# A change to a kernel

A Trainium2 kernel in raw Bass. Each change is traced through the code before it is run; then its result is given, and at the end why.

## The inputs

From the reference program:

~~~python
kernel_name = 'mk_flamingo_gated_d1_seqx_r4_95a286'
~~~

The reference program's inputs, by name, type and shape:

~~~text
x: float32 [8, 512, 256]
ctx_1024: float32 [8, 512, 256]
g_xattn: float32 [1]
g_ffn: float32 [1]
L0_xattn_Wq: float32 [256, 256]
L0_xattn_bq: float32 [256]
L0_xattn_Wk: float32 [256, 256]
L0_xattn_bk: float32 [256]
L0_xattn_Wv: float32 [256, 256]
L0_xattn_bv: float32 [256]
L0_xattn_Wo: float32 [256, 256]
L0_xattn_bo: float32 [256]
L0_ffn_clip_x: float32 [1]
L0_ffn_clip_down: float32 [1]
L0_ffn_w_gate: float32 [704, 256]
L0_ffn_w_up: float32 [704, 256]
L0_ffn_w_down: float32 [256, 704]
~~~

## The kernel

This version passes the check below. Parts that the changes do not touch are left out, as marked.

~~~python
from contextlib import ExitStack
import numpy as np
import concourse.bass as bass
from concourse import mybir
F32 = mybir.dt.float32
BF16 = mybir.dt.bfloat16
ALU = mybir.AluOpType
ACT = mybir.ActivationFunctionType
AX = mybir.AxisListType
B, S, D = 8, 512, 256
H, HD = 16, 16
INNER = 704
P = 128
NT = B * S // P
TPB = S // P
KC = D // P
HPU = 4
UPB = H // HPU
NU = B * UPB
TERMS_Q = (0, 0, 0, 1, 1, 2)
TERMS_K = (0, 1, 2, 0, 1, 0)
NTERM = len(TERMS_Q)
ROWS = NTERM * HD
MROWS = 2
EPS = 1e-5
QMAX = 127.0
MAGIC = 12582912.0
SCALE = HD ** -0.5
NI = INNER // P
REST = INNER - NI * P
NIC = NI + 1
NROW = 2 * NIC + KC * NIC * P // D
PAIRS = NT // 8
SLOTS = 2 * NI + 1
DMA = 16
def over_batches(eng, body, count, peel_last):
    body(0)
    with eng.Fori(1, count - 1 if peel_last else count) as b:
        body(b)
    if peel_last:
        body(count - 1)
def wait_if(eng, sem, value):
    if not isinstance(value, int) or value > 0:
        eng.wait_ge(sem, value)
def is_first(b):
    return isinstance(b, int) and b == 0
def beyond_second(b):
    return not isinstance(b, int) or b >= 2
def is_last(b):
    return isinstance(b, int) and b == B - 1
def build(nc, a, scratch, out_dram):
    top = ExitStack()
    with top:
        def sb(stack, name, shape, dt=F32):
            return stack.enter_context(nc.sbuf_tensor(name, shape, dt))
        def ps(stack, name, shape, dt=F32):
            return stack.enter_context(nc.psum_tensor(name, shape, dt))
        def sem(name):
            return top.enter_context(nc.semaphore(name))
        X = sb(top, "X", [P, NT, D])
        V = sb(top, "V", [P, NT, D])
# ... lines 62 to 72 left out
        wf = sb(top, "wf", [P, NROW, D])
# ... lines 74 to 79 left out
        WD = NROW - KC
# ... lines 81 to 85 left out
        LN_CONST = (0.5, 0.25, 1.0 / D, EPS, -0.5)
# ... lines 87 to 92 left out
        LN_STEPS = 9
# ... lines 94 to 114 left out
        def ln_power(eng, k, b):
            eng.wait_ge(ln_step[k], LN_STEPS * (b + 1))
            nc.gpsimd.tensor_tensor(rstd[:, bass.ds(TPB * b, TPB)], ln_tmp[k][7][:], ln_const[:, 4, :], ALU.pow).then_inc(ln_ready[k], 1)
# ... lines 118 to 127 left out
        NLOAD = 2 * NTERM * DMA
        def load_unit(sp, b, g, which=(0, 1)):
            both = ((k6[g], TERMS_K, 2), (q6[g], TERMS_Q, 0))
            for dst, terms, c0 in (both[w] for w in which):
                for t, n in enumerate(terms):
                    src = scratch[n, c0 + g // 2, (g % 2) * 64:(g % 2) * 64 + 64, bass.ds(b * S, S)]
                    sp.dma_start(dst[t * HD:(t + 1) * HD, :, :], src.rearrange("(h d) t -> d h t", d=HD)).then_inc(unit_in[g], DMA)
# ... lines 135 to 186 left out
        NSTORE = 3 * DMA
        def lag(b, i, n):
            return TPB * b + (i - n)
        def tiles(eng, step, lags):
            def body(b):
                for i in range(TPB):
                    step(TPB * b + i, i, False)
            over_batches(eng, body, B, False)
            for i in range(lags):
                step(NT + i, i, True)
        def behind(T, n):
            return not isinstance(T, int) or T >= n
        CONSTS = 6
# ... lines 200 to 204 left out
                def store(b, hf):
                    wait_if(sp, lo_ready, TPB * b + 2 * hf + 2)
                    for n in range(3):
                        sp.dma_start(scr_v[n, :, :, bass.ds(b * S + hf * 2 * P, 2 * P)], parts[hf][n][:]).then_inc(stored[hf], DMA)
                def body(b, unit=None):
                    for hf in range(2):
                        if not is_first(b):
                            sp.wait_ge(v_ready, TPB * (b - 1) + 2 * hf + 2)
                            sp.dma_start(ctx[hf][:], ctx_v[:, :, bass.ds(b * S + hf * 2 * P, 2 * P)]).then_inc(ctx_in[hf], DMA)
                            store(b - 1, hf)
                        if unit is not None:
                            load_unit(sp, 0, unit, (hf,))
                x_v = a["x"].rearrange("(t p) d -> p t d", p=P)
                def load_x(i, lo, hi):
                    sp.dma_start(X[:, lo:hi, :], x_v[:, lo:hi, :]).then_inc(x_in[i], DMA)
# ... lines 220 to 287 left out
                def body(b):
                    for i in range(TPB):
                        step(TPB * b + i, b, i, False)
# ... lines 291 to 318 left out
                def body(b):
                    for i in range(TPB):
                        step(TPB * b + i, b, i, 0)
# ... lines 322 to 358 left out
                def statistics(b, i):
                    for t in (2 * i, 2 * i + 1):
                        nc.vector.bn_stats(stats[:, bass.ds(TPB * b + t, 1), :].rearrange("p o s -> p (o s)"),
                                           X[:, bass.ds(TPB * b + t, 1), :].rearrange("p o d -> p (o d)")).then_inc(stats_ready[0], 1)
# ... lines 363 to 417 left out
                def step(T, i, tail):
                    if behind(T, 1) and tail < 2:
                        q = (i - 1) % 2
                        pool.wait_ge(rot_ready, T)
                        if behind(T, 3):
                            pool.wait_ge(qkT_ready, T - 2)
                        nc.gpsimd.tensor_tensor(qk[q][:], rc[q][:], rs[q][:], ALU.add).then_inc(roped, 1)
                    if behind(T, 2):
                        j = (i - 2) % TPB
                        pool.wait_ge(mid_ready, T - 1)
                        nc.gpsimd.tensor_tensor(parts[j // 2][2][:, :, (j % 2) * P:(j % 2 + 1) * P], r1[i % 2][:],
                                                parts[j // 2][1][:, :, (j % 2) * P:(j % 2 + 1) * P], ALU.subtract).then_inc(lo_ready, 1)
                def body(b):
                    for i in range(TPB):
                        step(TPB * b + i, i, 0)
                        if i == 2 and not is_last(b):
                            ln_power(pool, 0, b + 1)
# ... lines 435 to 502 left out
        def bank(i):
            return i % 3 if i < 15 else 1
        def wait_bank_read(eng, read, u, i):
            n = 16 * u + i
            back = {0: 4, 1: 2, 2: 4, 15: 2}.get(i, 3)
            if not isinstance(n, int) or n >= back:
                eng.wait_ge(read, n - back + 1)
        NWT = 5
        mx_bf = [m[:].bitcast(BF16).rearrange("p (n q) -> p n q", q=P) for m in mx_ps]
        tail_ps = [mx_ps[1][:], mx_ps[2][:]]
        def is_tail(b):
            return isinstance(b, int) and b == B
        with nc.Block() as block:
            @block.sync
            def _(sp):
                def max_rows(n, g):
                    sp.wait_ge(mrow_ready, n + 1)
                    for i in range(MROWS):
                        sp.dma_start(q6[g][ROWS + i:ROWS + i + 1, :, :].rearrange("o h (t p) -> o (h t) p", p=P),
                                     mrow[g % 2][i * HPU * TPB:(i + 1) * HPU * TPB, :]).then_inc(mrow_in[g], DMA)
                def body(b):
                    for g in range(UPB):
                        u = UPB * b + g
                        nb, ng = (b + 1, g - 1) if g else (b, 3)
                        if not (is_last(b) and g):
                            if not (is_first(b) and g == 0):
                                sp.wait_ge(st_ready, 16 * u)
                            load_unit(sp, nb, ng)
                        if not (is_last(b) and g == 3):
                            max_rows(u + 1, (g + 1) % UPB)
# ... lines 533 to 539 left out
                def max_taken(b, g):
                    pe.wait_ge(mrow_ready, UPB * b + g + 2)
                def scores(b, g, kt, h):
                    u, i = UPB * b + g, HPU * kt + h
                    wait_bank_read(pe, exp_done, u, i)
                    nc.tensor.matmul(st_ps[bank(i)][:], k6[g][:, h, kt * P:(kt + 1) * P], q6[g][:, h, :], start=True, stop=True).then_inc(st_ready, 1)
                def query_scores(b, g, h, qt):
                    i = TPB * h + qt
                    wait_bank_read(pe, mx_read, UPB * b + g, i)
                    nc.tensor.matmul(mx_ps[bank(i)][:], q6[g][0:ROWS, h, qt * P:(qt + 1) * P], k6[g][0:ROWS, h, :],
                                     start=True, stop=True).then_inc(mx_ready, 1)
                def weigh(b, g, kt):
                    u = UPB * b + g
                    pe.wait_ge(exp_done, 16 * u + HPU * (kt + 1))
                    if kt == 0:
                        pe.wait_ge(v_unit, u + 1)
                        if not (is_first(b) and g == 0):
                            pe.wait_ge(oT_ready, u)
                    for h in range(HPU):
                        last = nc.tensor.matmul(pv_ps[32 * h:32 * h + 32, :], v_u[g % 2][:, kt, h, :], prob[kt % 2][:, h, :],
                                                start=(kt == 0), stop=(kt == TPB - 1))
                    last.then_inc(pv_done, 1)
                def max_transpose(b, g):
                    u = UPB * b + g
                    pe.wait_ge(msplit_ready, u + 2)
                    if is_first(b) and g < 2:
                        wait_if(pe, mrow_ready, u + 1)
                    else:
                        pe.wait_ge(attn_ready, u - 1)
                    nc.tensor.transpose(misc_ps[0:2 * HPU * TPB, 0:P // 2].bitcast(BF16),
                                        msplit[(g + 1) % 2][:].rearrange("p n c -> p (n c)"), identb[:]).then_inc(maxT_ready, 1)
                jobs = [wfq[:, w * NIC + i, c * P:(c + 1) * P] for w in range(2) for c in range(KC) for i in range(NIC)]
                jobs += [wdq[:, c, i * P:(i + 1) * P] for i in range(NIC) for c in range(KC)]
                def weight_transpose(n):
                    pe.wait_ge(w_int, 1)
                    pe.wait_ge(mx_read, 16 * NU)
                    wait_if(pe, wT_kept, n - 1)
                    for i, src in enumerate(jobs[8 * n:8 * n + 8]):
                        last = nc.tensor.transpose(mx_bf[n % 2][:, i, :], src, identb[:])
                    last.then_inc(wT_ready, 1)
                def down_scales():
                    pe.wait_ge(diag_ready, KC)
                    pe.wait_ge(wT_kept, 4)
                    for c in range(KC):
                        last = nc.tensor.matmul(mx_ps[1][:, c * P:(c + 1) * P], onesf[:], diag[:, c, :], start=True, stop=True, skip_group_check=True)
                    last.then_inc(ds_ready, 1)
# ... lines 586 to 682 left out
                def exps(b, g, kt, hs):
                    s = TPB * (UPB * b + g) + kt
                    for h in hs:
                        act.wait_ge(st_ready, HPU * s + h + 1)
                        if h == 0 and not (is_first(b) and g == 0 and kt < 2):
                            act.wait_ge(pv_done, s - 1)
                        nc.scalar.activation(prob[kt % 2][:, h, :], st_ps[bank(HPU * kt + h)][:], ACT.Exp, scale=SCALE).then_inc(exp_done, 1)
                def take_max(b, g):
                    act.wait_ge(maxT_ready, UPB * b + g + 2)
                    nc.scalar.activation(mrow[(g + 1) % 2][:], misc_ps[0:2 * HPU * TPB, 0:P // 2].bitcast(BF16), ACT.Copy).then_inc(mrow_ready, 1)
                def take_out(b, g):
                    u = UPB * b + g
                    act.wait_ge(pv_done, TPB * u)
                    if not (is_first(b) and g <= 1):
                        act.wait_ge(outT_ready, u - 1)
                    nc.scalar.activation(oT[:], pv_ps[:], ACT.Copy).then_inc(oT_ready, 1)
                def take_attn(b, hf):
                    act.wait_ge(atT_ready, 2 * (b - 1) + hf + 1)
                    src = mx_ps[0] if is_tail(b) and hf else misc_ps
                    nc.scalar.activation(attnT[:, hf].rearrange("p t c q -> p (t c q)"), src[:], ACT.Copy).then_inc(attnT_ready, 1)
                def body(b):
                    for g in range(UPB):
                        for kt in range(TPB):
                            if kt == 1 and not (is_first(b) and g == 0):
                                take_out(b, g)
                            exps(b, g, kt, (0, 1))
                            if kt == 1 and not (is_last(b) and g == 3):
                                take_max(b, g)
                            if kt >= 2 and g == 1 and not is_first(b):
                                take_attn(b, kt - 2)
                            exps(b, g, kt, (2, 3))
                take_max(0, -1)
                over_batches(act, body, B, True)
                take_out(B, 0)
                for hf in range(2):
                    take_attn(B, hf)
            @block.vector
            def _(dve):
                def maxima(b, g, h, qts):
                    for qt in qts:
                        n = 16 * (UPB * b + g) + 4 * h + qt
                        dve.wait_ge(mx_ready, n + 1)
                        nc.vector.tensor_reduce(negm[g % 2][:, h * TPB + qt:h * TPB + qt + 1], mx_ps[bank(TPB * h + qt)][:], op=ALU.max,
                                                axis=AX.X, negate=True).then_inc(mx_read, 1)
                def normalise(b, g):
                    n = UPB * b + g - 1
                    dve.wait_ge(outT_ready, n)
                    src = misc_ps[:].rearrange("p (t h e) -> p t h e", t=TPB, h=HPU)
                    nc.vector.reciprocal(recip[:], src[:, :, :, HD]).then_inc(recip_ready, 1)
                    dve.wait_ge(recip_ready, n)
                    og = (g - 2) % UPB
                    dst = attn[:, :, og * HPU * HD:(og + 1) * HPU * HD].rearrange("p t (h d) -> p t h d", d=HD)
                    nc.vector.tensor_tensor(dst, src[:, :, :, 0:HD], recip[:].unsqueeze(3).broadcast_to([P, TPB, HPU, HD]), ALU.mult)\
                        .then_inc(attn_ready, 1)
                def residual(b, hf):
                    dve.wait_ge(wo_ready, 2 * (b - 1) + hf + 1)
                    dve.wait_ge(xb_ready, b)
                    xt = X[:, bass.ds(TPB * (b - 1) + 2 * hf, 2), :]
                    src = tail_ps[hf] if is_tail(b) else misc_ps[:]
                    nc.vector.tensor_tensor(xt, src.rearrange("p (t d) -> p t d", t=2), xt, ALU.add).then_inc(x1_ready, 1)
                def x1_statistics(b, hf):
                    dve.wait_ge(x1_ready, 2 * (b - 1) + hf + 1)
                    for t in range(2):
                        T = TPB * (b - 1) + 2 * hf + t
                        nc.vector.bn_stats(stats[:, bass.ds(T, 1), :].rearrange("p o s -> p (o s)"),
                                           X[:, bass.ds(T, 1), :].rearrange("p o d -> p (o d)")).then_inc(stats_ready[1], 1)
                def x1_normalise(b):
                    dve.wait_ge(ln_ready[1], b + 1)
                    for t in range(TPB):
                        T = TPB * b + t
                        nc.vector.tensor_scalar(V[:, bass.ds(T, 1), :].rearrange("p o d -> p (o d)"), X[:, bass.ds(T, 1), :].rearrange("p o d -> p (o d)"),
                                                mean[:, bass.ds(T, 1)], rstd[:, bass.ds(T, 1)], ALU.subtract, ALU.mult).then_inc(xn_done, 1)
                def x1_largest(b):
                    dve.wait_ge(xn_done, TPB * (b + 1))
                    nc.vector.tensor_reduce(xmax[:, bass.ds(b, 1)], V[:, bass.ds(TPB * b, TPB), :], op=ALU.max, axis=AX.XY, apply_absolute_value=True)
                def body(b):
                    for g in range(UPB):
                        mb, mg = (b, g + 2) if g < 2 else (b + 1, g - 2)
                        ahead = not (is_last(b) and g >= 2)
                        for kt in range(TPB):
                            if ahead:
                                maxima(mb, mg, kt, (0, 1))
                            if kt == 0 and not (is_first(b) and g < 2):
                                normalise(b, g)
                            if kt == 2 and g >= 2 and not is_first(b):
                                residual(b, g - 2)
                            if ahead:
                                maxima(mb, mg, kt, (2, 3))
                            if kt == 3 and g >= 2 and not is_first(b):
                                x1_statistics(b, g - 2)
                            if g == 1 and kt == 2 and beyond_second(b):
                                x1_largest(b - 2)
                            if is_last(b) and g >= 2 and 4 * (g - 2) + kt < NWT:
                                keep_weights(4 * (g - 2) + kt)
                            if is_last(b) and g == 3 and kt == 1:
                                dve.wait_ge(ds_ready, 1)
                                nc.vector.tensor_scalar(dscale[:], mx_ps[1][:, 0:D], tanhg[:, 1:2], None, ALU.mult).then_inc(ds_read, 1)
                pieces = [(wgT[:].rearrange("p c (i q) -> p (c i) q", q=P), 0, 12), (wuT[:].rearrange("p c (i q) -> p (c i) q", q=P), 12, 24),
                          (wdT[:].rearrange("p i (c q) -> p (i c) q", q=P), 24, 36)]
                def keep_weights(n):
                    dve.wait_ge(wT_ready, n + 1)
                    for dst, lo, hi in pieces:
                        s0, s1 = max(lo, 8 * n), min(hi, 8 * n + 8)
                        if s0 < s1:
                            last = nc.vector.tensor_copy(dst[:, s0 - lo:s1 - lo, :], mx_bf[n % 2][:, s0 - 8 * n:s1 - 8 * n, :])
                    last.then_inc(wT_kept, 1)
                for c in range(KC):
                    nc.vector.tensor_scalar(bv_rep[:, c, :], onesf[:], bv_col[:, c:c + 1], None, ALU.mult).then_inc(bv_ready, 1)
                nc.vector.tensor_scalar(woT[:], wo_raw[:], tanhg[:, 0:1], None, ALU.mult).then_inc(bv_ready, 1)
                for h in range(HPU):
                    maxima(0, 0, h, range(TPB))
                dve.wait_ge(wobv_ready, 1)
                nc.vector.tensor_tensor(bo_b[:], misc_ps[:, 0:D], bo_raw[:], ALU.add).then_inc(bo_ready, 1)
                for h in range(HPU):
                    maxima(0, 1, h, range(TPB))
                dve.wait_ge(bo_ready, 1)
                nc.vector.tensor_scalar(bo_b[:], bo_b[:], tanhg[:, 0:1], None, ALU.mult).then_inc(bo_ready, 1)
                for c in range(KC):
                    nc.vector.tensor_scalar(diag[:, c, :], ident[:], wscale[:, WD + c:WD + c + 1], None, ALU.mult).then_inc(diag_ready, 1)
                body(0)
                body(1)
                with dve.Fori(2, B - 1) as b:
                    body(b)
                body(B - 1)
                normalise(B, 0)
                normalise(B, 1)
                x1_normalise(B - 2)
                x1_largest(B - 2)
                for hf in range(2):
                    residual(B, hf)
                    x1_statistics(B, hf)
                x1_normalise(B - 1)
                x1_largest(B - 1)
            @block.gpsimd
            def _(pool):
                for i in range(2):
                    nc.gpsimd.memset(v_u[i][:, :, :, HD:32], 0.0).then_inc(v_blank, 1)
                pool.wait_ge(v_blank, 2)
                for i in range(2):
                    nc.gpsimd.memset(v_u[i][:, :, :, HD:HD + 1], 1.0).then_inc(v_blank, 1)
                def split_max(b, g):
                    u = UPB * b + g
                    pool.wait_ge(mx_read, 16 * u + 16)
                    if not (is_first(b) and g < 2):
                        pool.wait_ge(maxT_ready, u - 1)
                    nc.gpsimd.tensor_tensor(msplit[g % 2][:, 0, :], negm[g % 2][:], onesf[:, 0:HPU * TPB], ALU.mult).then_inc(msplit_step, 1)
                    pool.wait_ge(msplit_step, u + 1)
                    nc.gpsimd.tensor_tensor(msplit[g % 2][:, 1, :], negm[g % 2][:], msplit[g % 2][:, 0, :], ALU.subtract).then_inc(msplit_ready, 1)
                def unit_values(b, g):
                    u = UPB * b + g
                    if not (is_first(b) and g < 2):
                        pool.wait_ge(pv_done, TPB * (u - 1))
                    src = V[:, bass.ds(TPB * b, TPB), g * HPU * HD:(g + 1) * HPU * HD].rearrange("p t (h d) -> p t h d", d=HD)
                    nc.gpsimd.tensor_copy(v_u[g % 2][:, :, :, 0:HD], src).then_inc(v_unit, 1)
                def body(b):
                    for g in range(UPB):
                        if not (is_last(b) and g == 3):
                            nb, ng = (b, g + 1) if g < 3 else (b + 1, 0)
                            split_max(nb, ng)
                            unit_values(nb, ng)
                        if g == 0 and beyond_second(b):
                            ln_moments(nc.gpsimd, pool, 1, b - 2)
                            ln_power(pool, 1, b - 2)
                            x1_normalise(b - 2)
                        if g == 2:
                            for t in range(TPB):
                                xt = X[:, bass.ds(TPB * b + t, 1), :].rearrange("p o d -> p (o d)")
                                last = nc.gpsimd.tensor_tensor(xt, xt, bo_b[:], ALU.add)
                            last.then_inc(xb_ready, 1)
                def x1_normalise(b):
                    pool.wait_ge(ln_ready[1], b + 1)
                    tiles = bass.ds(TPB * b, TPB)
                    m, s = (v[:, tiles].unsqueeze(2).broadcast_to([P, TPB, D]) for v in (mean, rstd))
                    nc.gpsimd.tensor_tensor(V[:, tiles, :], X[:, tiles, :], m, ALU.subtract).then_inc(xn_step, 1)
                    pool.wait_ge(xn_step, b + 1)
                    nc.gpsimd.tensor_tensor(V[:, tiles, :], V[:, tiles, :], s, ALU.mult).then_inc(xn_done, TPB)
                pool.wait_ge(v_blank, 4)
                unit_values(0, 0)
                split_max(0, 0)
                for i in range(2 * NIC):
                    nc.gpsimd.tensor_scalar(wf[:, i, :], wf[:, i, :], winv[:, i:i + 1], MAGIC, ALU.mult, ALU.add)
                for c in range(KC):
                    last = nc.gpsimd.tensor_scalar(wd[:, c, :], wd[:, c, :], winv[:, WD + c:WD + c + 1], MAGIC, ALU.mult, ALU.add)
                last.then_inc(w_step, 1)
                pool.wait_ge(w_step, KC + 2)
                nc.gpsimd.tensor_scalar(wfq[:], wf[:], -MAGIC, 1.0, ALU.add, ALU.mult).then_inc(w_int, 1)
                pool.wait_ge(bo_ready, 2)
                body(0)
                body(1)
                with pool.Fori(2, B - 1) as b:
                    body(b)
                body(B - 1)
                for b in (B - 2, B - 1):
                    ln_moments(nc.gpsimd, pool, 1, b)
                    ln_power(pool, 1, b)
        psB.close()
        stB.close()
        mid.close()
        hmax = sb(top, "hmax", [P, PAIRS * SLOTS])
        amax = sb(top, "amax", [P, 2])
        gmax = sb(top, "gmax", [P, 2])
        ascale = sb(top, "ascale", [P, 2])
        ainv = sb(top, "ainv", [P, 2])
        gscale = sb(top, "gscale", [P, 2 * NIC])
        hst = sb(top, "hst", [P, PAIRS * SLOTS, 512])
        stD = ExitStack()
        wf_flat = wf[:].rearrange("p r n -> p (r n)")
        sil = [wf_flat[:, 512 * i:512 * (i + 1)] for i in range(3)]
        upb = [wf_flat[:, 512 * (3 + i):512 * (4 + i)] for i in range(2)]
        xq = [sb(stD, f"xq{i}", [P, 4, D], BF16) for i in range(2)]
        xqT = [sb(stD, f"xqT{i}", [P, KC, 512], BF16) for i in range(2)]
        psD = ExitStack()
        g_ps = [ps(psD, f"g_ps{i}", [P, 512]) for i in range(3)]
        u_ps = [ps(psD, f"u_ps{i}", [P, 512]) for i in range(3)]
        xqT_ps = ps(psD, "xqT_ps", [P, KC, 512], BF16)
        amax_ready = sem("amax_ready")
        gmax_ready = sem("gmax_ready")
        ascale_step = sem("ascale_step")
        ascale_ready = sem("ascale_ready")
        xs_ready = sem("xs_ready")
        xr_ready = sem("xr_ready")
        xq_ready = sem("xq_ready")
        xqT_ready = sem("xqT_ready")
        xqT_kept = sem("xqT_kept")
        gu_ready = sem("gu_ready")
        sil_ready = sem("sil_ready")
        upb_ready = sem("upb_ready")
        hv_ready = sem("hv_ready")
        hg_ready = sem("hg_ready")
        hmax_ready = sem("hmax_ready")
        SLOT = [(0, c) for c in range(NI)] + [(None, NI)] + [(1, c) for c in range(NI)]
        BY_POOL = (1, 4, 7, 9)
        NPOOL = len(BY_POOL)
        NDVE = SLOTS - NPOOL
        def before(p, s, n):
            return (p, s - n) if s >= n else (p - 1, s - n + SLOTS)
        def ring_user(p, s):
            return before(p, s, 3 if s >= SLOTS % 3 else 2)
        def wait_product(eng, p, s):
            if s in BY_POOL:
                eng.wait_ge(hg_ready, NPOOL * p + BY_POOL.index(s) + 1)
            else:
                eng.wait_ge(hv_ready, NDVE * p + sum(t not in BY_POOL for t in range(s + 1)))
        def no_slot(p):
            return isinstance(p, int) and p < 0
        def over_pairs(eng, body, peel_last=False):
            body(0)
            with eng.Fori(1, PAIRS - 1 if peel_last else PAIRS) as p:
                body(p)
            if peel_last:
                body(PAIRS - 1)
        def last_pair(p):
            return isinstance(p, int) and p == PAIRS - 1
        with nc.Block() as block:
            @block.tensor
            def _(pe):
                def transpose_chunk(p, k):
                    n = 2 * p + k
                    pe.wait_ge(xq_ready, n + 1)
                    wait_if(pe, xqT_kept, n)
                    for kc in range(KC):
                        for t in range(4):
                            last = nc.tensor.transpose(xqT_ps[:, kc, t * P:(t + 1) * P], xq[k][:, t, kc * P:(kc + 1) * P], identb[:])
                    last.then_inc(xqT_ready, 1)
                def body(p):
                    for s, (ck, c) in enumerate(SLOT):
                        if s == 0:
                            pe.wait_ge(xqT_kept, 2 * p + 1)
                        if s == NI:
                            pe.wait_ge(xqT_kept, 2 * p + 2)
                        up, us = ring_user(p, s)
                        if not no_slot(up):
                            pe.wait_ge(sil_ready, SLOTS * up + us + 1)
                            if us in BY_POOL:
                                pe.wait_ge(upb_ready, NPOOL * up + BY_POOL.index(us) + 1)
                            else:
                                wait_product(pe, up, us)
                        r = s % 3
                        for dst, w in ((g_ps[r], wgT), (u_ps[r], wuT)):
                            if ck is None:
                                for k in range(2):
                                    lo = NI * P + k * REST
                                    for kc in range(KC):
                                        last = nc.tensor.matmul(dst[k * REST:(k + 1) * REST, :], w[:, kc, lo:lo + REST], xqT[k][:, kc, :],
                                                                start=(kc == 0), stop=(kc == KC - 1))
                            else:
                                for kc in range(KC):
                                    last = nc.tensor.matmul(dst[:], w[:, kc, c * P:(c + 1) * P], xqT[ck][:, kc, :],
                                                            start=(kc == 0), stop=(kc == KC - 1))
                        last.then_inc(gu_ready, 1)
                        if s == 1:
                            transpose_chunk(p, 1)
                        if s == 7 and not last_pair(p):
                            transpose_chunk(p + 1, 0)
                transpose_chunk(0, 0)
                over_pairs(pe, body, True)
            @block.scalar
            def _(act):
                def scale_chunk(p, k):
                    x = V[:, bass.ds(8 * p + 4 * k, 4), :]
                    nc.scalar.activation(x, x, ACT.Copy, bias=MAGIC, scale=ainv[:, 0:1]).then_inc(xs_ready, 1)
                def keep_chunk(p, k):
                    act.wait_ge(xqT_ready, 2 * p + k + 1)
                    nc.scalar.activation(xqT[k][:], xqT_ps[:], ACT.Copy).then_inc(xqT_kept, 1)
                def body(p):
                    for s, (ck, c) in enumerate(SLOT):
                        act.wait_ge(gu_ready, SLOTS * p + s + 1)
                        up, us = ring_user(p, s)
                        if not no_slot(up):
                            wait_product(act, up, us)
                        nc.scalar.activation(sil[s % 3], g_ps[s % 3][:], ACT.Silu, scale=gscale[:, c:c + 1]).then_inc(sil_ready, 1)
                        if s in BY_POOL:
                            j = BY_POOL.index(s)
                            if not (isinstance(p, int) and p == 0 and j < 2):
                                act.wait_ge(hg_ready, NPOOL * p + j - 1)
                            nc.scalar.activation(upb[j % 2], u_ps[s % 3][:], ACT.Copy, scale=gscale[:, NIC + c:NIC + c + 1]).then_inc(upb_ready, 1)
                        if s == 1:
                            keep_chunk(p, 1)
                        if not last_pair(p):
                            if s == 0:
                                scale_chunk(p + 1, 0)
                            if s == 6:
                                scale_chunk(p + 1, 1)
                            if s == 7:
                                keep_chunk(p + 1, 0)
                act.wait_ge(ascale_ready, 1)
                for k in range(2):
                    scale_chunk(0, k)
                keep_chunk(0, 0)
                over_pairs(act, body, True)
            @block.vector
            def _(dve):
                def clip_above(p, k):
                    n = 2 * p + k
                    dve.wait_ge(xs_ready, n + 1)
                    if not (isinstance(p, int) and p == 0):
                        dve.wait_ge(xqT_ready, n - 1)
                    nc.vector.tensor_scalar(xq[k][:], V[:, bass.ds(8 * p + 4 * k, 4), :], MAGIC, QMAX, ALU.subtract, ALU.min)\
                        .then_inc(xr_ready, 1)
                def clip_below(p, k):
                    dve.wait_ge(xr_ready, 2 * p + k + 1)
                    nc.vector.tensor_scalar(xq[k][:], xq[k][:], -QMAX - 1.0, None, ALU.max).then_inc(xq_ready, 1)
                def largest(p, s):
                    n = SLOTS * p + s
                    wait_product(dve, p, s)
                    nc.vector.tensor_reduce(hmax[:, bass.ds(n, 1)], hst[:, bass.ds(n, 1), :].rearrange("p o t -> p (o t)"), op=ALU.max,
                                            axis=AX.X, apply_absolute_value=True).then_inc(hmax_ready, 1)
                PREPARE = ((2, clip_above, 0), (3, clip_below, 0), (8, clip_above, 1), (9, clip_below, 1))
                def body(p):
                    for s, (ck, c) in enumerate(SLOT):
                        if s not in BY_POOL:
                            n = SLOTS * p + s
                            dve.wait_ge(sil_ready, n + 1)
                            nc.vector.scalar_tensor_tensor(hst[:, bass.ds(n, 1), :].rearrange("p o t -> p (o t)"), u_ps[s % 3][:],
                                                           gscale[:, NIC + c:NIC + c + 1], sil[s % 3], ALU.mult, ALU.mult).then_inc(hv_ready, 1)
                        if not last_pair(p):
                            for at, clip, k in PREPARE:
                                if s == at:
                                    clip(p + 1, k)
                        bp, bs = before(p, s, 3)
                        if not no_slot(bp):
                            largest(bp, bs)
                nc.vector.tensor_reduce(amax[:, 0:1], xmax[:], op=ALU.max, axis=AX.X).then_inc(amax_ready, 1)
                dve.wait_ge(gmax_ready, 1)
                nc.vector.tensor_scalar(ascale[:, 0:1], gmax[:, 0:1], clips[:, 0:1], None, ALU.mult).then_inc(ascale_step, 1)
                dve.wait_ge(ascale_step, 1)
                nc.vector.tensor_scalar(gscale[:], wscale[:, 0:2 * NIC], ascale[:, 0:1], None, ALU.mult)
                nc.vector.reciprocal(ainv[:, 0:1], ascale[:, 0:1]).then_inc(ascale_ready, 1)
                for k in range(2):
                    clip_above(0, k)
                    clip_below(0, k)
                over_pairs(dve, body, True)
                for s in range(SLOTS - 3, SLOTS):
                    largest(PAIRS - 1, s)
                dve.wait_ge(hmax_ready, PAIRS * SLOTS)
                nc.vector.tensor_reduce(amax[:, 1:2], hmax[:], op=ALU.max, axis=AX.X).then_inc(amax_ready, 1)
            @block.gpsimd
            def _(pool):
                def body(p):
                    for s in range(SLOTS):
                        if s in BY_POOL:
                            j = BY_POOL.index(s)
                            pool.wait_ge(upb_ready, NPOOL * p + j + 1)
                            nc.gpsimd.tensor_tensor(hst[:, bass.ds(SLOTS * p + s, 1), :].rearrange("p o t -> p (o t)"), upb[j % 2], sil[s % 3],
                                                    ALU.mult).then_inc(hg_ready, 1)
                pool.wait_ge(amax_ready, 1)
                nc.gpsimd.partition_all_reduce(gmax[:, 0:1], amax[:, 0:1], P, bass.bass_isa.ReduceOp.max).then_inc(gmax_ready, 1)
                over_pairs(pool, body, True)
                pool.wait_ge(amax_ready, 2)
                nc.gpsimd.partition_all_reduce(gmax[:, 1:2], amax[:, 1:2], P, bass.bass_isa.ReduceOp.max)
        psD.close()
        stD.close()
        stE = ExitStack()
        v_flat = V[:].rearrange("p t d -> p (t d)")
        hq_even = sb(stE, "hq_even", [P, SLOTS, 512], BF16)
        hq = [hq_even[:], v_flat[:, 2048:2048 + SLOTS * 256].bitcast(BF16).rearrange("p (s n) -> p s n", n=512)]
        y1 = [v_flat[:, 512 * i:512 * (i + 1)].rearrange("p (t d) -> p t d", t=2) for i in range(2)]
        y2 = [v_flat[:, 512 * (2 + i):512 * (3 + i)].rearrange("p (t d) -> p t d", t=2) for i in range(2)]
        psE = ExitStack()
        y_ps = [ps(psE, f"y_ps{i}", [P, 2, D]) for i in range(4)]
        e_step = sem("e_step")
        e_scaled = sem("e_scaled")
        hs_ready = sem("hs_ready")
        hr_ready = sem("hr_ready")
        hq_ready = sem("hq_ready")
        GROUPS = [(s, min(s + 2, SLOTS)) for s in range(0, SLOTS, 2)]
        NG = len(GROUPS)
        def group_of(s):
            return next(j for j, (lo, hi) in enumerate(GROUPS) if s < hi)
        y_ready = sem("y_ready")
        y1_ready = sem("y1_ready")
        y2_ready = sem("y2_ready")
        out_done = [sem(f"out_done{i}") for i in range(2)]
        def over_pairs_2(eng, body):
            body(0, 0)
            body(1, 1)
            with eng.Fori(1, PAIRS // 2) as pp:
                for odd in range(2):
                    body(2 * pp + odd, odd)
        with nc.Block() as block:
            @block.vector
            def _(dve):
                nc.vector.tensor_scalar(ascale[:, 1:2], gmax[:, 1:2], clips[:, 1:2], None, ALU.mult).then_inc(e_step, 1)
                dve.wait_ge(e_step, 1)
                nc.vector.reciprocal(ainv[:, 1:2], ascale[:, 1:2]).then_inc(e_scaled, 1)
                nc.vector.tensor_scalar(dscale[:], dscale[:], ascale[:, 1:2], None, ALU.mult).then_inc(e_step, 1)
                dve.wait_ge(e_step, 2)
                def scale_out(p, m):
                    n = 4 * p + m
                    dve.wait_ge(y_ready, n + 1)
                    if not (isinstance(p, int) and p == 0 and m < 2):
                        dve.wait_ge(y2_ready, n - 1)
                    nc.vector.tensor_tensor(y1[m % 2], y_ps[m][:], dscale[:].unsqueeze(1).broadcast_to([P, 2, D]), ALU.mult).then_inc(y1_ready, 1)
                def clip_above(p, odd, j):
                    lo, hi = GROUPS[j]
                    dve.wait_ge(hs_ready, NG * p + j + 1)
                    if not (isinstance(p, int) and p < 2):
                        dve.wait_ge(y_ready, 4 * (p - 2) + (2 if hi <= NI else 4))
                    nc.vector.tensor_scalar(hq[odd][:, lo:hi, :], hst[:, bass.ds(SLOTS * p + lo, hi - lo), :], MAGIC, QMAX, ALU.subtract, ALU.min)\
                        .then_inc(hr_ready, 1)
                def clip_below(p, odd, j):
                    lo, hi = GROUPS[j]
                    dve.wait_ge(hr_ready, NG * p + j + 1)
                    nc.vector.tensor_scalar(hq[odd][:, lo:hi, :], hq[odd][:, lo:hi, :], -QMAX - 1.0, None, ALU.max).then_inc(hq_ready, 1)
                def body(p, odd):
                    first = isinstance(p, int) and p == 0
                    for j in range(NG):
                        clip_above(p, odd, j)
                        if j:
                            clip_below(p, odd, j - 1)
                        if not first and j < 2:
                            scale_out(p - 1, 2 + j)
                        if j >= NG - 2:
                            scale_out(p, j - (NG - 2))
                    clip_below(p, odd, NG - 1)
# ... lines 1138 to 1141 left out
            def _(act):
                def body(p):
                    for lo, hi in GROUPS:
                        h = hst[:, bass.ds(SLOTS * p + lo, hi - lo), :]
                        nc.scalar.activation(h, h, ACT.Copy, bias=MAGIC, scale=ainv[:, 1:2]).then_inc(hs_ready, 1)
                act.wait_ge(e_scaled, 1)
                over_pairs(act, body)
# ... lines 1149 to 1173 left out
                def add_residual(p, m):
                    n = 4 * p + m
                    pool.wait_ge(y1_ready, n + 1)
                    if not (isinstance(p, int) and p == 0 and m < 2):
                        pool.wait_ge(out_done[m % 2], DMA * (2 * p + m // 2))
                    nc.gpsimd.tensor_tensor(y2[m % 2], y1[m % 2], X[:, bass.ds(8 * p + 2 * m, 2), :], ALU.add).then_inc(y2_ready, 1)
                def body(p):
                    if not (isinstance(p, int) and p == 0):
                        for m in (2, 3):
                            add_residual(p - 1, m)
                    for m in (0, 1):
                        add_residual(p, m)
# ... lines 1186 to 1189 left out
            def _(sp):
                out_v = out_dram.rearrange("(t p) d -> p t d", p=P)
                def body(p):
                    for m in range(4):
                        sp.wait_ge(y2_ready, 4 * p + m + 1)
                        sp.dma_start(out_v[:, bass.ds(8 * p + 2 * m, 2), :], y2[m % 2]).then_inc(out_done[m % 2], DMA)
                over_pairs(sp, body)
                for i in range(2):
                    sp.wait_ge(out_done[i], 2 * PAIRS * DMA)
        psE.close()
        stE.close()
def rope_table():
    inv = (np.float32(1.0) / np.power(np.float32(10000.0), np.arange(0, HD, 2, dtype=np.float32) / np.float32(HD))).astype(np.float32)
    freq = np.arange(S, dtype=np.float32)[:, None] * inv[None, :]
    emb = np.concatenate([freq, freq], axis=-1)
    sign = np.concatenate([-np.ones(HD // 2), np.ones(HD // 2)]).astype(np.float32)
    return np.concatenate([np.cos(emb), np.sin(emb) * sign], axis=-1).astype(np.float32)
def kernel(x, ctx_1024, g_xattn, g_ffn, L0_xattn_Wq, L0_xattn_bq, L0_xattn_Wk, L0_xattn_bk, L0_xattn_Wv, L0_xattn_bv,
# ... lines 1208 to 1220 left out
    for name, value in flat.items():
        value = np.ascontiguousarray(value)
        arrays[f"in_{name}"] = value
        aps[name] = nc.dram_tensor(f"in_{name}", value.shape, mybir.dt.from_np(value.dtype), kind="ExternalInput").ap()
    scratch = nc.dram_tensor("qk_parts", (3, 4, P, B * S), BF16, kind="Internal").ap()
    out = nc.dram_tensor("out", (B * S, D), F32, kind="ExternalOutput").ap()
# ... lines 1227 to 1230 left out
~~~

## The check

Each version is built for the chip and then run in the instruction-level simulator with its race detector on. The run must end, and the outputs must be finite and agree with the reference within bounds. A version can fail by a data race, a semaphore race, a deadlock, NaN or inf, wrong values, a read of memory that it has not written, or a refusal by the build. The simulator fills memory that was never written with NaN and refuses most reads of bytes that still belong to an earlier tile.

## Change 1, to the kernel above

~~~diff
--- before.py
+++ after.py
@@ -911,7 +911,7 @@
         hg_ready = sem("hg_ready")
         hmax_ready = sem("hmax_ready")
         SLOT = [(0, c) for c in range(NI)] + [(None, NI)] + [(1, c) for c in range(NI)]
-        BY_POOL = (1, 4, 7, 9)
+        BY_POOL = (1, 3, 6, 8)
         NPOOL = len(BY_POOL)
         NDVE = SLOTS - NPOOL
         def before(p, s, n):
~~~

### Trace

1. The diff has one hunk. `BY_POOL` goes from `(1, 4, 7, 9)` to `(1, 3, 6, 8)`. It touches which slots the Pool multiplies into `hst`, the order of `hv_ready`, `hg_ready` and `upb_ready`, the rings `sil[0..2]`, `upb[0..1]`, `g_ps` and `u_ps`, and every call of `wait_product`. `NPOOL` stays 4 and `NDVE` stays 7. No shape changes.

2. Constants: NI = 704 // 128 = 5, SLOTS = 11, PAIRS = 32 // 8 = 4. SLOT 0 to 4 is chunk 0, slot 5 is the shared rest, and 6 to 10 is chunk 1. DVE slots become 0, 2, 4, 5, 7, 9, 10. The sum in `wait_product` gives 1, 2, 3, 4, 5, 6, 7 for them, which matches the increments per pair. Pool slots give 1 to 4. Counting is consistent.

3. Could the new order deadlock? `largest(bp, bs)` runs three slots late: at s=6 it waits for Pool slot 3, at s=9 for slot 6, and at s=0 of the next pair for slot 8. Each needs only `upb_ready` from an ACT step already reachable. ACT at slot 6 waits for product 3, and Pool product 3 needs the ACT copy of slot 3. No cycle appears.

4. The `upb` ring: ACT waits `hg_ready >= NPOOL * p + j - 1` before writing `upb[j % 2]`. For p=0, j=2 (slot 6) that is 1, the product of slot 1, last reader of `upb[0]`. For p=1, j=0 it is 3, the product of slot 6. For p=1, j=1 it is 4, the product of slot 8. The ring is closed by that line.

5. The `sil` and PSUM rings inside a pair use `s % 3`. `ring_user` for s=3 gives 0, s=4 gives 1 (Pool), s=6 gives 3 (Pool), s=9 gives 6 (Pool), and s=10 gives 7. All name the true previous user, so the branch on `us in BY_POOL` waits on the right semaphore.

6. Across the pair edge `ring_user` is `before(p, s, 3 if s >= SLOTS % 3 else 2)`, with SLOTS % 3 = 2. For s=0 it gives (p-1, 9), ring 0, correct. For s=1 it gives (p-1, 10), ring 1, correct. For s=2, n=3 and s < n, so it gives (p-1, 2-3+11) = (p-1, 10). Slot 10 sits in ring 1, while the true previous user of ring 2 is slot 8 (8 % 3 = 2). Does waiting for slot 10 cover slot 8?

7. With the former tuple, slots 8 and 10 were both DVE slots on one counter, so `hv_ready` for slot 10 implied slot 8's product. Now slot 8 is the Pool's, its product increments `hg_ready`, and slot 10 is still DVE's. For p=1, s=2 ACT waits `hv_ready >= 7*0 + 7 = 7`, which says nothing of `hg_ready >= 4`.

8. Does another wait order the Pool's read of `sil[2]` (p=0, s=8) before ACT's write of `sil[2]` (p=1, s=2)? ACT at p=1, s=1 waits `hg_ready >= 3`, slot 6 only. The value 4 is waited for at s=3, after the write. ACT's `gu_ready` wait leads to PE, which at s=2 waits `sil_ready` and `hv_ready` for slot 10, and at s=0 the product of slot 9 on `hv_ready`.

9. Through DVE: the product of slot 10 is issued after `largest(0, 6)`, so it carries `hg_ready` 3. `largest(0, 8)`, which waits for 4, stands at p=1, s=0, behind that slot's product. PE and ACT have no need of any p=1 DVE product before s=3. `keep_chunk(p, 1)` at s=1 rests on `transpose_chunk`, which waits `xq_ready` for `clip_below` at s=9 of pair 0, before `largest(0, 6)`. No path carries the fourth `hg_ready`.

10. So ACT's `nc.scalar.activation(sil[s % 3], ...)` at p=1, s=2 and the Pool's read of `sil[2]` in its slot 8 product are unordered on two engines. The same gap returns for pairs 2 and 3. The Trainium skill states that engines run in parallel and synchronize only through semaphores.

11. PSUM at the same place: PE at s=2 overwrites `u_ps[2]`, last read by ACT's `upb` copy for slot 8. PE waits for `sil_ready` of slot 10, a later ACT instruction; the skill calls ACT's queue strict FIFO, so this is weaker as a suspicion and not needed for the verdict.

12. Operands remain legal: Pool reads only SBUF (`upb`, `sil`) and writes `hst`. Slot 5, with its odd split, stays on DVE. No space changes. The forecast is a data race on `sil[2]` at the start of the second pair, from a missing order that holds on every schedule; no deadlock or build fault precedes it.

Verdict before the run: it fails with a data race (chance of passing: 4 in 100).

### Result

The version failed with a data race.

~~~text
RaceCondition: Single-core race (core 0)
WRITE(wf) without proper synchronization with prior op READ(wf) which is Pool instruction #339, but this WRITE is only synchronized with Pool instructions through #338.
Prior Instruction I-5829 :  PL TensorTensor wait:S[upb_ready]>=4 out=[dt.float32@hst_set+4096:[[22528, 128], [1, 512]]] in=[dt.float32@wf_set+2048:[[4608, 128], [1, 512]], dt.float32@wf_set+1024:[[4608, 128], [1, 512]]] op=AluOpType.mult  update:S[hg_ready]++1
Current Instruction I-5328 : ACT Activation wait:S[hv_ready]>=R[Activation_tmp_5308] out=[dt.float32@wf_set+1024:[[4608, 128], [1, 512]]] in=[dt.float32@g_ps2_set:[[512, 128], [1, 512]], 0, dt.float32@gscale_set+2:[[12, 128], [1, 1]], 0] func=ActivationFunctionType.Silu  update:S[sil_ready]++1
~~~

## Trying a fix

Steps 6 to 10 found it: `wf_set+1024` is `sil[2]`, read by the Pool's slot 8 product (`upb_ready>=4`, Pool #339) and overwritten by ACT's Silu, which waits on `hv_ready`. `ring_user` must name slot 8, five slots back, for s=2; this serves PE and ACT together.

~~~diff
--- before.py
+++ after.py
@@ -918,5 +918,5 @@
             return (p, s - n) if s >= n else (p - 1, s - n + SLOTS)
         def ring_user(p, s):
-            return before(p, s, 3 if s >= SLOTS % 3 else 2)
+            return before(p, s, 3 if s >= 3 else (2, 2, 5)[s])
         def wait_product(eng, p, s):
             if s in BY_POOL:
~~~

At s=2 of a later pair, ACT now waits for `hg_ready` 4 * p, and PE for slot 8's `sil_ready` and `upb_ready`. The dropped wait for slot 10 already stands at s=1 on both engines. Pool product 8 needs only an earlier ACT copy, so no cycle forms, and later Pool increments follow the counted ones. Counts and space stay unchanged; a hidden second fault is the small remaining risk. Chance of passing: 93 in 100.

The patched version passed the check.

The run confirms that naming slot 8 for s=2 removes the race under the race detector; the patched version was not run on a chip. The patch cures the fault and keeps `BY_POOL = (1, 3, 6, 8)` whole. It adds no order beyond the reuse of ring 2: PE and ACT both waited for slot 10 already at s=1. Both callers of `ring_user` share the mended line, so no other place is left to mend.

## Why change 1 failed

Where no drain or barrier stands between, a buffer may be rewritten by another engine only after its true last reader has signalled, and another count covers that reader only where it is ordered after it, through the same engine's in-order counter or through waits between the engines. With `(1, 4, 7, 9)`, slots 8 and 10 were both DVE slots, so `hv_ready` for slot 10 covered slot 8 although `ring_user` named the wrong slot. On a chip the order is missing too: the skill overview calls unsynchronized concurrent access a real hazard. Harm needs a Pool late by several ACT slots (not run).

The trace in hindsight. The forecast was right. Step 6 decided it, with `ring_user` naming slot 10 where slot 8 was the user, and steps 7 to 9 showed that the fourth Pool product is left out.

The message settles the pair in step 10. Its recurrence in pairs 2 and 3 was not run. Step 11's doubt about `u_ps[2]` is not named in the message. In the patched version PE at s=2 waits for `upb_ready` 4p, which names ACT's slot 8 copy directly, so the doubt no longer arises.

To carry over. When work slots move between engines that count on separate semaphores, recompute for every ring reuse, above all across the loop edge, which slot truly used the buffer last and whether the slot waited for is ordered after that use, by a shared in-order counter or by another wait.
